# A change to a kernel

A Trainium2 kernel in raw Bass. Each change is traced through the code before it is run; then its result is given, and at the end why.

## The inputs

From the reference program:

~~~python
kernel_name = 'mk_flamingo_gated_d4_seqx_r8_f17b95'
~~~

The reference program's inputs, by name, type and shape:

~~~text
x: float32 [16, 64, 128]
ctx_1024: float32 [16, 64, 128]
mask_BxS_ff1: float32 [16, 64]
mask_BxS2_ik0: int32 [16, 64]
g_xattn: float32 [4]
g_ffn: float32 [4]
L0_ffn_gate_w: float32 [8, 128]
L0_ffn_gate_b: float32 [8]
L0_ffn_w1: float32 [8, 128, 512]
L0_ffn_b1: float32 [8, 512]
L0_ffn_w2: float32 [8, 512, 128]
L0_ffn_b2: float32 [8, 128]
L1_xattn_wq: float32 [128, 128]
L1_xattn_bq: float32 [128]
L1_xattn_wk: float32 [128, 128]
L1_xattn_bk: float32 [128]
L1_xattn_wv: float32 [128, 128]
L1_xattn_bv: float32 [128]
L1_xattn_wo: float32 [128, 128]
L1_xattn_bo: float32 [128]
L1_ffn_Wg: float32 [8, 128]
L1_ffn_W1: float32 [8, 352, 128]
L1_ffn_W2: float32 [8, 128, 352]
L1_ffn_W3: float32 [8, 352, 128]
L2_xattn_Ws: float32 [128, 128]
L2_xattn_W: float32 [128, 128]
L2_xattn_w: float32 [128, 1]
L2_xattn_b: float32 [1, 128]
L2_xattn_Wcw: float32 [1, 128]
L2_xattn_bcw: float32 [1]
L2_xattn_Wcb: float32 [1, 128]
L2_xattn_bcb: float32 [1]
L2_ffn_Wg: float32 [16, 128]
L2_ffn_W1: float32 [16, 128, 128]
L2_ffn_b1: float32 [16, 128]
L2_ffn_W2: float32 [16, 128, 128]
L2_ffn_b2: float32 [16, 128]
L2_ffn_W3: float32 [16, 128, 128]
L2_ffn_b3: float32 [16, 128]
L3_xattn_W_q: float32 [128, 128]
L3_xattn_W_k: float32 [128, 128]
L3_xattn_W_v: float32 [128, 128]
L3_xattn_W_o: float32 [128, 128]
L3_ffn_shared_up: float32 [1, 128, 512]
L3_ffn_shared_down: float32 [1, 512, 128]
L3_ffn_routed_up: float32 [8, 128, 512]
L3_ffn_routed_down: float32 [8, 512, 128]
L3_ffn_router_w: float32 [128, 8]
~~~

## The kernel

This version passes the check below. Parts that the changes do not touch are left out, as marked.

~~~python
from contextlib import ExitStack
import numpy as np
import concourse.bass as bass
from concourse import mybir
F32 = mybir.dt.float32
F32R = mybir.dt.float32r
BF16 = mybir.dt.bfloat16
I32 = mybir.dt.int32
ACT = mybir.ActivationFunctionType
ALU = mybir.AluOpType
AX = mybir.AxisListType.X
P = 128
B, S = 16, 64
T = B * S
TILES = T // P
HALF = T // 2
HT = TILES // 2
HEADS, HD = 16, 8
PAIRS = B // 2
EPS = 1e-5
DECAY = 0.9
NEG = -1e30
class Moe:
    def __init__(self, layer, experts, hidden, gated, unroll, topk, routed=None):
        self.layer, self.experts, self.gated, self.unroll, self.topk = layer, experts, gated, unroll, topk
        self.routed = routed or experts
        self.chunks = [(f, min(P, hidden - f)) for f in range(0, hidden, P)]
        self.n = len(self.chunks) * (2 if gated else 1)
        self.steps = self.n * unroll
        self.up = hidden * (2 if gated else 1)
        self.width = self.up + P * len(self.chunks)
        self.hidden = hidden
        self.total = self.n * experts
        self.bodies = -(-experts // unroll)
        self.loop_end = (experts - 2 * unroll) // unroll + 1
    def run(self, eng, body):
        body(0)
        if self.loop_end > 1:
            with eng.Fori(1, self.loop_end) as it:
                body(it)
        for it in range(max(self.loop_end, 1), self.bodies):
            body(it)
MOES = [
    Moe(0, 8, 512, False, 2, 2),
    Moe(1, 8, 352, True, 2, 2),
    Moe(2, 16, 128, True, 4, 4),
    Moe(3, 9, 512, False, 2, 2, routed=8),
]
def bcast(ap, dim, count):
    shape = list(ap.shape)
    return ap.unsqueeze(dim).broadcast_to(shape[:dim] + [count] + shape[dim:])
def flamingo(nc, a, out):
    ctx = ExitStack()
    with ctx:
        def sb(name, shape, dt=F32):
            return ctx.enter_context(nc.sbuf_tensor(name, shape, dt))
        def sem(name):
            return ctx.enter_context(nc.semaphore(name))
        x = sb("x", [P, T])
        n = sb("n", [P, T])
        n_hi = sb("n_hi", [P, T], F32R)
        n_lo = sb("n_lo", [P, T], F32R)
        xc = sb("xc", [P, T])
        sq = sb("sq", [P, T])
        diag = sb("diag", [P, T])
        ctxT = sb("ctxT", [P, T])
        kT = [sb("kT1", [P, T]), sb("kT3", [P, T])]
        vblk = [sb("vblk1", [P, B, 8, 18]), sb("vblk3", [P, B, 8, 18])]
        txt = sb("txt", [P, T])
        uv = sb("uv", [P, 2, S])
        work = sb("work", [P, 12 * T])
        wslot = max(m.width * m.unroll for m in MOES)
        w_f32 = sb("w_f32", [P, wslot])
        w_hi = sb("w_hi", [P, wslot], F32R)
        w_lo = sb("w_lo", [P, wslot], F32R)
        h_act = sb("h_act", [P, 2, T])
        h_hi = sb("h_hi", [P, 2, T], F32R)
        h_lo = sb("h_lo", [P, 2, T], F32R)
        g_sb = sb("g_sb", [P, 2, T])
        y_g = sb("y_g", [P, 2, T])
        ident = sb("ident", [P, P])
        ident16 = sb("ident16", [P, P], BF16)
        mean_w = sb("mean_w", [P, P])
        ones_w = sb("ones_w", [P, P])
        minus_half = sb("minus_half", [P, TILES])
        tg = sb("tg", [P, 8])
        rope = sb("rope", [P, 4, S])
        hmask = sb("hmask", [P, HEADS])
        perm = sb("perm", [P, P])
        sel = {8: sb("sel8", [P, 8, P], BF16), 16: sb("sel16", [P, 16, P], BF16)}
        revi = {8: sb("revi8", [P, 8]), 16: sb("revi16", [P, 16]), 4: sb("revi4", [P, 4])}
        wqk = sb("wqk", [P, 12, P])
        abias = sb("abias", [P, 7])
        l2w = sb("l2w", [P, 2, P])
        l2pad = sb("l2pad", [P, 63])
        l2uvpad = sb("l2uvpad", [P, 2, 62])
        l2b = sb("l2b", [P, 3])
        qmask = sb("qmask", [P, S], I32)
        mbias = sb("mbias", [P, 2, S])
        wg = [sb(f"wg{m.layer}", [P, m.routed]) for m in MOES]
        gb0 = sb("gb0", [P, 8])
        b1_0 = sb("b1_0", [P, 32])
        b2_0 = sb("b2_0", [P, 8])
        b1_2, b2_2, b3_2 = sb("b1_2", [P, 16]), sb("b2_2", [P, 16]), sb("b3_2", [P, 16])
        var_eps = sb("var_eps", [P, TILES])
        rstd = sb("rstd", [P, TILES])
        rt = {k: sb(f"rt_{k}", [P, TILES, 16]) for k in ("lg", "cur", "e", "a", "c", "s", "sg", "w")}
        rt_m = sb("rt_m", [P, 4, 4 * TILES])
        gsp = sb("gsp", [P, TILES, 3 * 16], BF16)
        gT = sb("gT", [P, T], BF16)
        mx = sb("mx", [P, 2, HEADS])
        rsum = sb("rsum", [P, 2, HEADS])
        ao = sb("ao", [P, 2, P])
        st2 = sb("st2", [P, 6, 8])
        ps = ctx.enter_context(nc.psum_tensor("ps", [P, 8, 512], F32))
        kexp = work[:, 0:8 * T].rearrange("p (r b h k) -> p r b h k", r=4, b=2, h=HEADS)
        s_sub = work[:, 8 * T:10 * T].rearrange("p (r c) -> p r c", r=2)
        p_exp, p_tr = y_g, g_sb
        qT, aoT = xc, sq
        PSUMS = 2 * T
# ... lines 121 to 132 left out
        mo = [{k: sem(f"m{m.layer}_{k}") for k in ["g_full", "gcp", "hid", "act", "hi", "h_ready", "h_used", "gate", "acc", "whu", "whd", "wlu", "wld"]
              + ["mul"] * m.gated + ["xn"] * (m.layer == 3)} for m in MOES]
        w_in = [[sem(f"w{m.layer}_in{u}") for u in range(m.unroll)] for m in MOES]
        s_out = sem("s_out")
        def linker(eng, s):
            count = [0]
            def link(ins):
                count[0] += 1
                ins.then_inc(s, 1)
                eng.wait_ge(s, count[0])
            return link
        def half(t):
            return slice(t * HALF, (t + 1) * HALF)
        def sum_of(g):
            b, f = g // 2, (g // 2) * S + 32 * (g % 2)
            return (sums[:, g % 3].rearrange("p (f s) -> p f s", s=S), bcast(xc[:, f:f + 32], 2, S), bcast(txt[:, b * S:(b + 1) * S], 1, 32))
        small = [
            (tg, "g_rows"), (ident, "c_ident"), (ident16, "c_ident16"), (rope, "c_rope"), (hmask, "c_hmask"), (perm, "c_perm"),
            (sel[8], "c_sel8"), (sel[16], "c_sel16"), (revi[8], "c_revi8"), (revi[16], "c_revi16"), (revi[4], "c_revi4"),
            (wqk, "w_attn"), (abias, "b_attn"), (l2w, "w_l2"), (l2pad, "w_l2pad"), (l2uvpad, "w_l2uv"), (l2b, "b_l2"), (qmask, "mask_rows"),
            (wg[0], "wg0"), (wg[1], "wg1"), (wg[2], "wg2"), (wg[3], "wg3"), (gb0, "gb0"), (b1_0, "b1_0"), (b2_0, "b2_0"),
            (b1_2, "b1_2"), (b2_2, "b2_2"), (b3_2, "b3_2"),
        ]
        SMALL = 16 * len(small)
        block = ctx.enter_context(nc.Block())
        @block.sync
        def _(sp):
            sp.dma_start(x[:, :], a["xT"]).then_inc(in_x, 16)
            sp.dma_start(ctxT[:, :], a["ctxT"]).then_inc(in_ctx, 16)
            for tile, name in small:
                dst = tile[:]
                sp.dma_start(dst, a[name]).then_inc(in_small, 16)
            def load(m, u, e, body):
                dst = w_f32[:, u * m.width:(u + 1) * m.width]
                src = a[f"w{m.layer}"][bass.ds(e, 1)].rearrange("e p w -> (e p) w")
                sp.dma_start(dst, src).then_inc(w_in[m.layer][u], 16)
            for m in MOES:
                if m.layer:
                    sp.wait_ge(mo[m.layer - 1]["wld"], MOES[m.layer - 1].experts)
                for u in range(m.unroll):
                    load(m, u, u, 0)
                def body(it):
                    for u in range(m.unroll):
                        if not isinstance(it, int) or (it + 1) * m.unroll + u < m.experts:
                            sp.wait_ge(mo[m.layer]["wld"], it * m.unroll + u + 1)
                            load(m, u, (it + 1) * m.unroll + u, it)
                m.run(sp, body)
# ... lines 180 to 184 left out
        def _(pe):
            def norm(j):
                for t in range(2):
# ... lines 188 to 192 left out
                    if j == 1 and t == 0:
                        pe.wait_ge(pre["uvcp"], 2)
                        pe.wait_ge(pre["txtcp"], 2)
                        pe.wait_ge(pre["vcp"], 8)
                    pe.matmul(ps[:, t], mean_w[:, :], x[:, half(t)], start=True, stop=True).then_inc(ln["mean"], 1)
                for t in range(2):
                    pe.wait_ge(ln["sq"], 2 * j + t + 1)
# ... lines 200 to 203 left out
                for t in range(2):
                    pe.wait_ge(ln["diag"], 2 * j + t + 1)
                    pe.matmul(ps[:, 4 + t], ones_w[:, :], diag[:, half(t)], start=True, stop=True).then_inc(ln["bc"], 1)
            def prepare():
                pe.wait_ge(in_ctx, 16)
                pe.wait_ge(in_small, SMALL)
                for i, w0 in enumerate((2, 8)):
                    for t in range(2):
# ... lines 212 to 214 left out
                        pe.matmul(ps[:, slot], wqk[:, w0], ctxT[:, half(t)], start=True, stop=True)
                        pe.matmul(ps[:, slot + 1], wqk[:, w0 + 1], ctxT[:, half(t)], start=True, stop=True).then_inc(pre["proj"], 1)
                for i, w0 in enumerate((4, 10)):
                    for q in range(4):
# ... lines 219 to 226 left out
                for t in range(2):
                    pe.matmul(ps[:, 6 + t], l2w[:, 0], ctxT[:, half(t)], start=True, stop=True).then_inc(pre["txt"], 1)
                pe.wait_ge(pre["k"], 4)
                for r in range(2):
# ... lines 231 to 235 left out
            def attention(i):
                w0 = 6 * i
                for t in range(2):
                    pe.wait_ge(ln["n"], 2 * (2, 6)[i] + t + 1)
                    pe.matmul(ps[:, 2 * t], wqk[:, w0], n[:, half(t)], start=True, stop=True)
                    pe.matmul(ps[:, 2 * t + 1], wqk[:, w0 + 1], n[:, half(t)], start=True, stop=True).then_inc(at["q"], 1)
                base = PAIRS * i
                def scores(p):
# ... lines 244 to 256 left out
                def turn(p):
                    g = base + p
                    pe.wait_ge(at["exp"], g + 1)
                    for hp in range(8):
                        if hp % 4 == 0 and g:
                            pe.wait_ge(at["trcp"], 2 * g - 1 + hp // 4)
                        mm = pe.transpose(ps[:, 4 + hp // 4, (hp % 4) * P:(hp % 4 + 1) * P],
                                          p_exp[:, p % 2, hp * P:(hp + 1) * P], ident[:, :])
                        if hp % 4 == 3:
                            mm.then_inc(at["tr"], 1)
                def values(p):
                    g = base + p
                    if g:
                        pe.wait_ge(at["ao"], g)
                    for hp in range(8):
                        if hp % 4 == 0:
                            pe.wait_ge(at["trcp"], 2 * g + 1 + hp // 4)
                        for b in range(2):
                            mm = pe.matmul(ps[b * S:(b + 1) * S, 6, hp * 18:(hp + 1) * 18],
                                           p_tr[:, p % 2, hp * P + b * S:hp * P + (b + 1) * S],
                                           vblk[i][:, 2 * p + b, hp], start=True, stop=True)
                    mm.then_inc(at["pv"], 1)
                def turn_out(p):
                    g = base + p
                    pe.wait_ge(at["ao"], g + 1)
                    if g:
                        pe.wait_ge(at["aocp"], g)
                    if p == HT:
                        pe.wait_ge(x_done[0], (3, 7)[i])
                    pe.transpose(ps[:, 7, 0:P], ao[:, p % 2], ident[:, :]).then_inc(at["aot"], 1)
                def project(t):
                    pe.wait_ge(at["aocp"], base + HT * (t + 1))
                    pe.wait_ge(pre["wo"], i + 1)
                    pe.matmul(ps[:, 7], wqk[:, w0 + 5], aoT[:, half(t)], start=True, stop=True).then_inc(at["proj"], 1)
                scores(0)
                for p in range(PAIRS):
# ... lines 293 to 302 left out
            def pair_sums():
                for t in range(2):
                    pe.wait_ge(ln["n"], 2 * 4 + t + 1)
                    pe.matmul(ps[:, t], l2w[:, 1], n[:, half(t)], start=True, stop=True).then_inc(x2["feat"], 1)
                for g in range(2 * B):
                    pe.wait_ge(x2["tanh"], g + 1)
# ... lines 309 to 312 left out
                for r in range(2):
                    pe.wait_ge(x2["d"], r + 1)
                    for t in range(2):
                        pe.matmul(ps[:, 2 * r + t], ones_w[:, :], (diag, sq)[r][:, half(t)], start=True, stop=True).then_inc(x2["bc"], 1)
            def moe(m):
                s, L = mo[m.layer], m.layer
                j, N, U, E = 2 * L + 1, m.n, m.unroll, m.routed
                def wap(w, u, lo, size, rows=P):
                    return w[0:rows, u * m.width + lo:u * m.width + lo + size]
                def products(dst, w, u, lo, size, rows, hi, low, first=True, last=True):
                    passes = [(w_hi, hi), (w_hi, low), (w_lo, hi)]
                    for c, (wt, mv) in enumerate(passes):
                        for i in range(len(dst)):
                            mm = pe.matmul(dst[i], wap(wt, u, lo, size, rows), mv[i],
                                           start=(first and c == 0), stop=(last and c == 2))
                    return mm
                def up(it, k):
                    u, sl, step = (k // N) % U, k % 2, it * m.steps + k
                    if k % N == 0:
                        pe.wait_ge(s["wlu"], it * U + k // N + 1)
                    if not (isinstance(it, int) and step < 2):
                        pe.wait_ge(s["mul" if m.gated else "act"], step - 1)
                    if not m.gated:
                        f, size = m.chunks[k % N]
# ... lines 337 to 344 left out
                def down(it, k):
                    u, sl, step = (k // N) % U, k % 2, it * m.steps + k
                    pe.wait_ge(s["h_ready"], step + 1)
                    if k % N == 0:
                        pe.wait_ge(s["wld"], it * U + k // N + 1)
                        if not (isinstance(it, int) and step == 0):
                            pe.wait_ge(s["gate"], it * U + k // N)
                    ci = (k % N) // 2 if m.gated else k % N
                    f, size = m.chunks[ci]
                    ts = [k % 2] if m.gated else [0, 1]
                    hv = [[h[0:size, sl, 0:HALF] if m.gated else h[0:size, sl, half(t)] for t in ts] for h in (h_hi, h_lo)]
                    products([ps[:, 4 + t] for t in ts], w_hi, u, m.up + ci * P, P, size, hv[0], hv[1],
                             first=(ci == 0), last=(ci == len(m.chunks) - 1)).then_inc(s["h_used"], 1)
                def spread(it, k):
                    e = it * U + k // N
                    if isinstance(it, int) and e == 0:
                        pe.wait_ge(once["gT"], m.layer + 1)
                    else:
                        pe.wait_ge(s["gcp"], e)
                    for t in range(2):
                        mm = pe.matmul(ps[:, 6 + t], sel[E][:, bass.ds(e, 1)].rearrange("p a c -> p (a c)"), gT[:, half(t)], start=True, stop=True)
                    mm.then_inc(s["g_full"], 1)
# ... lines 367 to 369 left out
                mm.then_inc(once["logit"], 1)
                pe.wait_ge(ln["lo"], 2 * L + 2)
                up(0, 0)
                up(0, 1)
                def body(it):
                    for k in range(m.steps):
                        if isinstance(it, int) and it * m.steps + k >= m.total:
                            break
                        if not isinstance(it, int) or it * m.steps + k + 2 < m.total:
                            up(it, k + 2)
                        if isinstance(it, int) and it == 0 and k == max(N - 2, 0):
                            pe.wait_ge(once["gsp"], m.layer + 1)
                            for c in range(TILES):
                                mm = pe.transpose(ps[0:3 * E, 7].bitcast(BF16)[:, c * P:(c + 1) * P], gsp[:, c, 0:3 * E], ident16[:, :])
                            mm.then_inc(once["gtr"], 1)
                        if k % N == N - 1 and not (isinstance(it, int) and it * U + k // N >= E):
                            spread(it, k)
                        down(it, k)
# ... lines 388 to 404 left out
        @block.scalar
        def _(act):
            link = linker(act, act_link)
            def norm(j):
                for t in range(2):
                    act.wait_ge(ln["xc"], 2 * j + t + 1)
                    act.activation(sq[:, half(t)], xc[:, half(t)], ACT.Square).then_inc(ln["sq"], 1)
            def split_hi(m, it, k):
                s, U = mo[m.layer], m.unroll
                u, e = k % U, it * U + k
                act.wait_ge(w_in[m.layer][u], 16 * (it + k // U + 1))
                if not (isinstance(it, int) and e < U):
                    act.wait_ge(s["h_used"], m.n * (e - U + 1))
                o = u * m.width
                act.copy(w_hi[:, o:o + m.up], w_f32[:, o:o + m.up]).then_inc(s["whu"], 1)
                act.copy(w_hi[:, o + m.up:o + m.width], w_f32[:, o + m.up:o + m.width]).then_inc(s["whd"], 1)
            def first_weights(m):
                if m.layer:
                    act.wait_ge(mo[m.layer - 1]["h_used"], MOES[m.layer - 1].total)
                for u in range(m.unroll):
                    split_hi(m, 0, u)
            def prepare():
                for t in range(2):
                    act.wait_ge(pre["txt"], t + 1)
                    act.copy(txt[:, half(t)], ps[:, 6 + t]).then_inc(pre["txtcp"], 1)
                for r in range(2):
                    act.wait_ge(pre["uv"], r + 1)
                    act.copy(uv[:, r], ps[:, r, 0:S]).then_inc(pre["uvcp"], 1)
            def attention(i):
                base = PAIRS * i
                def out_copy(p):
                    act.wait_ge(at["aot"], base + p + 1)
                    if i == 0:
                        ins = act.activation(aoT[:, p * P:(p + 1) * P], ps[:, 7, 0:P], ACT.Identity, bias=abias[:, 6:7])
                    else:
                        ins = act.copy(aoT[:, p * P:(p + 1) * P], ps[:, 7, 0:P])
                    ins.then_inc(at["aocp"], 1)
                for p in range(PAIRS):
                    act.wait_ge(at["sub"], base + p + 1)
                    if base + p >= 2:
                        act.wait_ge(at["tr"], 2 * (base + p) - 2)
                    act.activation(p_exp[:, p % 2], s_sub[:, p % 2], ACT.Exp).then_inc(at["exp"], 1)
                    for hh in range(2):
                        act.wait_ge(at["tr"], 2 * (base + p) + hh + 1)
                        if base + p >= 2:
                            act.wait_ge(at["pv"], base + p - 1)
                        act.copy(p_tr[:, p % 2, half(hh)], ps[:, 4 + hh]).then_inc(at["trcp"], 1)
                    if p:
                        out_copy(p - 1)
                out_copy(PAIRS - 1)
            def pair_sums():
                for g in range(2 * B):
                    s, v = ("sumB", g // 3 + 1) if g % 3 == 2 else ("sumA", g - g // 3 + 1)
                    act.wait_ge(x2[s], v)
                    if g >= 3:
                        act.wait_ge(x2["dot"], g - 2)
                    act.activation(tanhs[:, g % 3], sums[:, g % 3], ACT.Tanh).then_inc(x2["tanh"], 1)
                act.wait_ge(x2["soft"], 1)
                act.activation(h_act[:, 0, 0:512], h_act[:, 1, 0:512], ACT.Exp).then_inc(x2["exp"], 1)
                act.wait_ge(x2["wb"], 1)
                for r in range(2):
                    act.activation(st2[:, 4 + r], st2[:, 2 + r], ACT.Tanh, bias=l2b[:, 1 + r:2 + r]).then_inc(x2["tw"], 1)
            def moe(m):
                s, L = mo[m.layer], m.layer
                N, U, E = m.n, m.unroll, m.routed
                if L == 2:
                    act.wait_ge(once["logit"], m.layer + 1)
                    act.activation(rt["e"][:, :, 0:E], ps[:, 6, 0:TILES * E].rearrange("p (c e) -> p c e", e=E), ACT.Sigmoid).then_inc(once["e"], 1)
                else:
                    act.wait_ge(once["cur"], (1, 2, 0, 3)[m.layer])
                    act.activation(rt["e"][:, :, 0:E], rt["sg"][:, :, 0:E], ACT.Exp).then_inc(once["e"], 1)
                def hidden(it, k):
                    step, sl = it * m.steps + k, k % 2
                    act.wait_ge(s["hid"], step + 1)
                    if not (isinstance(it, int) and step < 2):
                        act.wait_ge(s["h_ready"], step - 1)
                    if m.gated:
                        size = m.chunks[(k % N) // 2][1]
                        kw = {"bias": b1_2[:, bass.ds(it * U + k // N, 1)]} if L == 2 else {}
                        act.activation(h_act[0:size, sl, 0:HALF], ps[0:size, 2 * sl], ACT.Silu, **kw).then_inc(s["act"], 1)
                    else:
                        kw = {"bias": b1_0[:, bass.ds(it * m.steps + k, 1)]} if L == 0 else {}
                        act.activation(h_act[:, sl], ps[:, 2 * sl:2 * sl + 2].rearrange("p a c -> p (a c)"), ACT.Gelu, **kw).then_inc(s["act"], 1)
                def gates(it, k):
                    e = it * U + k
                    act.wait_ge(s["g_full"], e + 1)
                    if not (isinstance(it, int) and e < 2):
                        act.wait_ge(s["gate"], e - 1)
                    act.copy(g_sb[:, k % 2], ps[:, 6:8].rearrange("p a c -> p (a c)")).then_inc(s["gcp"], 1)
                def after(it, k):
                    if isinstance(it, int) and it == 0 and k == max(N - 2, 0) + 2:
                        act.wait_ge(once["gtr"], m.layer + 1)
                        act.copy(gT[0:3 * E, :], ps[0:3 * E, 7].bitcast(BF16)).then_inc(once["gT"], 1)
                    e = (k - 2) // N if (k - 2) % N == N - 1 else None
                    if e is not None and not (isinstance(it, int) and not 0 <= it * U + e < E):
                        gates(it, e)
                    e = (k - 3) // N if (k - 3) % N == N - 1 else None
                    if e is not None and not (isinstance(it, int) and not U <= it * U + e + U < m.experts):
                        split_hi(m, it, e + U)
                def body(it):
                    for k in range(m.steps):
                        if not isinstance(it, int) or it * m.steps + k < m.total:
                            hidden(it, k)
                        after(it, k)
# ... lines 509 to 537 left out
        def _(dve):
            link = linker(dve, dve_link)
            def norm(j):
# ... lines 541 to 543 left out
                for t in range(2):
                    dve.wait_ge(ln["var"], 2 * j + t + 1)
                    dve.tensor_scalar(var_eps[:, t * HT:(t + 1) * HT], ps[:, 2 + t, 0:HT], EPS, None, ALU.add).then_inc(ln["eps"], 1)
                if j == 0:
                    dve.wait_ge(in_small, SMALL)
                for t in range(2):
                    dve.wait_ge(ln["rstd"], 2 * j + t + 1)
                    dve.tensor_tensor(diag[:, half(t)].rearrange("p (c k) -> p c k", k=P), bcast(ident[:, :], 1, HT),
                                      bcast(rstd[:, t * HT:(t + 1) * HT], 2, P), ALU.mult).then_inc(ln["diag"], 1)
                for t in range(2):
                    dve.wait_ge(ln["bc"], 2 * j + t + 1)
                    dve.tensor_tensor(n[:, half(t)], xc[:, half(t)], ps[:, 4 + t], ALU.mult).then_inc(ln["n"], 1)
                if j % 2:
                    i = j // 2
                    for t in range(2):
                        dve.wait_ge(ln["n"], 2 * j + t + 1)
                        dve.tensor_copy(n_hi[:, half(t)], n[:, half(t)]).then_inc(ln["hi"], 1)
                        dve.wait_ge(ln["hi"], 2 * i + t + 1)
                        dve.tensor_tensor(n_lo[:, half(t)], n[:, half(t)], n_hi[:, half(t)].bitcast(F32), ALU.subtract).then_inc(ln["lo"], 1)
            def rotate(dst, t, banks, tab, bias):
                v = dst[:, half(t)].rearrange("p (b s) -> p b s", s=S)
                tmp = h_act[:, t, 0:HALF].rearrange("p (b s) -> p b s", s=S)
                b0 = abias[:, bias:bias + 1] if bias is not None else 0.0
                b1 = abias[:, bias + 1:bias + 2] if bias is not None else 0.0
                dve.scalar_tensor_tensor(v, ps[:, banks].rearrange("p (b s) -> p b s", s=S), b0, bcast(rope[:, tab], 1, 8), ALU.add, ALU.mult)
                link(dve.scalar_tensor_tensor(tmp, ps[:, banks + 1].rearrange("p (b s) -> p b s", s=S), b1, bcast(rope[:, tab + 1], 1, 8), ALU.add, ALU.mult))
                return dve.tensor_tensor(v, v, tmp, ALU.add)
            def prepare():
                for i in range(2):
                    for t in range(2):
                        dve.wait_ge(pre["proj"], 2 * i + t + 1)
                        rotate(kT[i], t, 2 * t, 2, 2 if i == 0 else None).then_inc(pre["k"], 1)
                for i in range(2):
                    for q in range(4):
# ... lines 578 to 585 left out
            def attention(i):
                base = PAIRS * i
                for t in range(2):
                    dve.wait_ge(at["q"], 2 * i + t + 1)
                    rotate(qT, t, 2 * t, 0, 0 if i == 0 else None).then_inc(at["qT"], 1)
                def soft(p):
                    g = base + p
                    dve.wait_ge(at["sc"], g + 1)
                    sc = ps[:, 2 * (p % 2):2 * (p % 2) + 2].rearrange("p a (h k) -> p (a h) k", k=S)
                    dve.tensor_reduce(mx[:, p % 2], sc, AX, ALU.max).then_inc(at["max"], 1)
                    dve.wait_ge(at["max"], g + 1)
                    if g >= 2:
                        dve.wait_ge(at["exp"], g - 1)
                    dve.tensor_tensor(s_sub[:, p % 2].rearrange("p (h k) -> p h k", k=S), sc, bcast(mx[:, p % 2], 2, S),
                                      ALU.subtract).then_inc(at["sub"], 1)
                def output(p):
                    g = base + p
                    dve.wait_ge(at["pv"], g + 1)
                    o = ps[:, 6, 0:144].rearrange("p (h c) -> p h c", c=9)
                    link(dve.reciprocal(rsum[:, p % 2], o[:, :, 8]))
                    if g >= 2:
                        dve.wait_ge(at["aot"], g - 1)
                    dve.tensor_tensor(ao[:, p % 2].rearrange("p (h d) -> p h d", d=HD), o[:, :, 0:HD], bcast(rsum[:, p % 2], 2, HD),
                                      ALU.mult).then_inc(at["ao"], 1)
                def update(t):
                    dve.wait_ge(at["proj"], 2 * i + t + 1)
                    bo = abias[:, 5:6] if i == 0 else 0.0
                    dve.scalar_tensor_tensor(x[:, half(t)], ps[:, 7], bo, x[:, half(t)], ALU.add, ALU.add).then_inc(x_done[t], 1)
                soft(0)
                for p in range(PAIRS):
# ... lines 616 to 621 left out
            def pair_sums():
                for t in range(2):
                    dve.wait_ge(x2["feat"], t + 1)
                    dve.tensor_scalar(xc[:, half(t)], ps[:, t], l2b[:, 0:1], None, ALU.add).then_inc(x2["fb"], 1)
                dve.wait_ge(x2["fb"], 2)
                for g in range(2 * B):
                    if g % 3 == 2:
                        continue
                    if g >= 3:
                        dve.wait_ge(x2["tanh"], g - 2)
                    dve.tensor_tensor(*sum_of(g), ALU.add).then_inc(x2["sumA"], 1)
                dve.wait_ge(x2["dot"], 2 * B)
                r3 = h_act[:, 1, 0:512].rearrange("p (f s) -> p f s", s=S)
# ... lines 635 to 649 left out
                for r in range(2):
                    link(dve.tensor_scalar(st2[:, 2 + r], st2[:, 4 + r], tg[:, 2:3], None, ALU.mult))
                    dve.tensor_tensor((diag, sq)[r][:, :].rearrange("p (c f) -> p c f", f=8), bcast(perm[:, :], 2, 8),
                                      bcast(st2[:, 2 + r], 1, P), ALU.mult).then_inc(x2["d"], 1)
                for t in range(2):
                    dve.wait_ge(x2["bc"], t + 1)
                    dve.tensor_tensor(xc[:, half(t)], n[:, half(t)], ps[:, t], ALU.mult).then_inc(x2["mb"], 1)
                for t in range(2):
                    dve.wait_ge(x2["bc"], t + 3)
                    dve.wait_ge(x2["mb"], t + 1)
                    link(dve.tensor_tensor(xc[:, half(t)], xc[:, half(t)], ps[:, 2 + t], ALU.add))
                    dve.tensor_tensor(x[:, half(t)], x[:, half(t)], xc[:, half(t)], ALU.add).then_inc(x_done[t], 1)
            def top(cur, count, width, big, chosen):
                m0, m1 = rt_m[:, 0, 0:TILES], rt_m[:, 1, 0:TILES]
                eq, c = rt["a"][:, :, 0:width], rt["c"][:, :, 0:width]
                for r in range(count):
                    link(dve.tensor_reduce(m0, cur, AX, ALU.max))
                    link(dve.tensor_tensor(eq, cur, bcast(m0, 2, width), ALU.is_equal))
                    link(dve.tensor_tensor(eq, eq, bcast(revi[width][:, :], 1, TILES), ALU.mult))
                    link(dve.tensor_reduce(m1, eq, AX, ALU.max))
                    link(dve.tensor_tensor(c, eq, bcast(m1, 2, width), ALU.is_equal))
                    link(dve.scalar_tensor_tensor(cur, c, -big, cur, ALU.mult, ALU.add))
                link(dve.tensor_scalar(chosen, cur, -big / 2, None, ALU.is_lt))
            def route(m):
# ... lines 674 to 693 left out
                link(dve.tensor_scalar(inv, inv, tg[:, 4 + L:5 + L], 2.5 if L == 2 else 1.0, ALU.mult, ALU.mult))
                dve.tensor_tensor(w, w, bcast(inv, 2, E), ALU.mult).then_inc(once["w"], 1)
            def moe(m):
                s, L = mo[m.layer], m.layer
                N, U, E = m.n, m.unroll, m.routed
                lg = ps[:, 6, 0:TILES * E].rearrange("p (c e) -> p c e", e=E)
                cur = rt["cur"][:, :, 0:E]
                if L == 0:
                    dve.wait_ge(once["logit"], m.layer + 1)
                    link(dve.tensor_tensor(rt["lg"][:, :, 0:E], lg, bcast(gb0[:, :], 1, TILES), ALU.add))
                    lg = rt["lg"][:, :, 0:E]
                if L != 2:
                    dve.wait_ge(once["logit"], m.layer + 1)
                    link(dve.tensor_reduce(rt_m[:, 3, 0:TILES], lg, AX, ALU.max))
                    dve.tensor_tensor(rt["sg"][:, :, 0:E], lg, bcast(rt_m[:, 3, 0:TILES], 2, E), ALU.subtract).then_inc(once["cur"], 1)
                    dve.wait_ge(once["cur"], (1, 2, 0, 3)[m.layer])
                    link(dve.tensor_copy(cur, rt["sg"][:, :, 0:E]))
                route(m)
                if L == 3:
                    dve.scalar_tensor_tensor(x[:, :], n[:, :], tg[:, 7:8], x[:, :], ALU.mult, ALU.add).then_inc(s["xn"], 1)
                def split(it, k):
                    step, sl = it * m.steps + k, k % 2
                    dve.wait_ge(s["act"], step + 1)
                    if m.gated:
                        size = m.chunks[(k % N) // 2][1]
                        ha = h_act[0:size, sl, 0:HALF]
                        b3 = b3_2[:, bass.ds(it * U + k // N, 1)] if L == 2 else 0.0
                        dve.scalar_tensor_tensor(ha, ps[0:size, 2 * sl + 1], b3, ha, ALU.add, ALU.mult).then_inc(s["mul"], 1)
                        dve.wait_ge(s["mul"], step + 1)
                        hi, lo = h_hi[0:size, sl, 0:HALF], h_lo[0:size, sl, 0:HALF]
                    else:
                        ha, hi, lo = h_act[:, sl], h_hi[:, sl], h_lo[:, sl]
                    if not (isinstance(it, int) and step < 2):
                        dve.wait_ge(s["h_used"], step - 1)
                    dve.tensor_copy(hi, ha).then_inc(s["hi"], 1)
                    dve.wait_ge(s["hi"], step + 1)
                    dve.tensor_tensor(lo, ha, hi.bitcast(F32), ALU.subtract).then_inc(s["h_ready"], 1)
                def gate(it, k):
                    e = it * U + k
                    yy, dst = ps[:, 4:6].rearrange("p a c -> p (a c)"), y_g[:, k % 2]
                    dve.wait_ge(s["h_used"], N * (e + 1))
                    if not (isinstance(it, int) and e < 2):
                        dve.wait_ge(s["acc"], e - 1)
                    if isinstance(it, int) and e >= E:
                        dve.tensor_scalar(dst, yy, tg[:, 4 + L:5 + L], None, ALU.mult).then_inc(s["gate"], 1)
                        return
                    dve.wait_ge(s["gcp"], e + 1)
                    b2 = {0: b2_0, 2: b2_2}.get(L)
                    if b2 is not None:
                        dve.scalar_tensor_tensor(dst, yy, b2[:, bass.ds(e, 1)], g_sb[:, k % 2], ALU.add, ALU.mult).then_inc(s["gate"], 1)
                    else:
                        dve.tensor_tensor(dst, yy, g_sb[:, k % 2], ALU.mult).then_inc(s["gate"], 1)
                def body(it):
                    for k in range(m.steps):
                        if isinstance(it, int) and it * m.steps + k >= m.total:
                            break
                        split(it, k)
                        if (k - 1) % N == N - 1 and not (isinstance(it, int) and it * m.steps + k < N):
                            gate(it, (k - 1) // N)
                m.run(dve, body)
                gate(m.bodies - 1, (m.experts - 1) % U)
            dve.memset(mean_w[:, :], 1.0 / P)
            dve.memset(ones_w[:, :], 1.0)
            dve.memset(minus_half[:, :], -0.5)
            dve.memset(gT[:, :], 0.0).then_inc(consts, 1)
# ... lines 759 to 767 left out
            dve.wait_ge(pre["kv"], 1)
            dve.tensor_tensor_scan(h_act[:, 1], h_act[:, 0], diag[:, :], 0.0, ALU.mult, ALU.add).then_inc(pre["scan"], 1)
            norm(0)
            dve.wait_ge(pre["scan"], 1)
            dve.wait_ge(tg_ready, 1)
            for t in range(2):
                dve.wait_ge(ln["n"], t + 1)
                link(dve.scalar_tensor_tensor(n[:, half(t)], n[:, half(t)], tg[:, 0:1], h_act[:, 1, half(t)], ALU.mult, ALU.mult))
                dve.tensor_tensor(x[:, half(t)], x[:, half(t)], n[:, half(t)], ALU.add).then_inc(x_done[t], 1)
            dve.tensor_scalar(wqk[:, 5], wqk[:, 5], tg[:, 1:2], None, ALU.mult).then_inc(pre["wo"], 1)
            dve.tensor_scalar(wqk[:, 11], wqk[:, 11], tg[:, 3:4], None, ALU.mult).then_inc(pre["wo"], 1)
            dve.wait_ge(pre["wo"], 2)
            prepare()
# ... lines 781 to 794 left out
            attention(1)
            norm(7)
            moe(MOES[3])
        @block.gpsimd
        def _(pool):
            link = linker(pool, pool_link)
            def norm(j):
                for t in range(2):
                    r = slice(t * HT, (t + 1) * HT)
                    pool.wait_ge(ln["eps"], 2 * j + t + 1)
                    pool.tensor_tensor(rstd[:, r], var_eps[:, r], minus_half[:, r], ALU.pow).then_inc(ln["rstd"], 1)
            def split_lo(m, it, k):
                s, U = mo[m.layer], m.unroll
                u, e = k % U, it * U + k
                o = u * m.width
                for hi, lo, c0, c1 in (("whu", "wlu", 0, m.up), ("whd", "wld", m.up, m.width)):
                    pool.wait_ge(s[hi], e + 1)
                    pool.tensor_tensor(w_lo[:, o + c0:o + c1], w_f32[:, o + c0:o + c1], w_hi[:, o + c0:o + c1].bitcast(F32),
                                       ALU.subtract).then_inc(s[lo], 1)
            def first_weights(m):
                for u in range(m.unroll):
                    split_lo(m, 0, u)
            def expand_keys(i, p):
                g = PAIRS * i + p
                if p >= 4:
                    pool.wait_ge(at["sc"], g - 3)
                src = kT[i][:, p * P:(p + 1) * P].rearrange("p (b k) -> p b k", b=2)
                for b in range(2):
                    ins = pool.tensor_tensor(kexp[:, p % 4, b], bcast(src[:, b], 1, HEADS), bcast(hmask[:, :], 2, S), ALU.mult)
                ins.then_inc(at["kexp"], 1)
            def pair_sums():
                pool.wait_ge(x2["fb"], 2)
                for g in range(2, 2 * B, 3):
                    if g >= 3:
                        pool.wait_ge(x2["tanh"], g - 2)
                    pool.tensor_tensor(*sum_of(g), ALU.add).then_inc(x2["sumB"], 1)
            def gate_parts(m):
                s, E = mo[m.layer], m.routed
                w = rt["w"][:, :, 0:E]
                part = [gsp[:, :, r * E:(r + 1) * E] for r in range(3)]
                pool.wait_ge(once["w"], m.layer + 1)
                link(pool.tensor_copy(part[0], w))
                link(pool.tensor_tensor(w, w, part[0], ALU.subtract))
                link(pool.tensor_copy(part[1], w))
                link(pool.tensor_tensor(w, w, part[1], ALU.subtract))
                pool.tensor_copy(part[2], w).then_inc(once["gsp"], 1)
            def moe(m):
# ... lines 842 to 845 left out
                def accumulate(it, k):
                    e = it * U + k
                    pool.wait_ge(s["gate"], e + 1)
                    if not (isinstance(it, int) and e == 0):
                        pool.wait_ge(s["acc"], e)
                    if isinstance(it, int) and e == m.experts - 1:
                        for t in range(2):
                            pool.tensor_tensor(x[:, half(t)], x[:, half(t)], y_g[:, k % 2, half(t)], ALU.add).then_inc(x_done[t], 1)
                    else:
                        pool.tensor_tensor(x[:, :], x[:, :], y_g[:, k % 2], ALU.add).then_inc(s["acc"], 1)
                def body(it):
                    for k in range(U):
                        if isinstance(it, int) and it * U + k >= m.experts:
                            break
                        accumulate(it, k)
                        if not isinstance(it, int) or it * U + k + U < m.experts:
                            split_lo(m, it, k + U)
# ... lines 863 to 890 left out
def constants():
# ... lines 892 to 894 left out
    for e in (8, 16):
# ... lines 896 to 899 left out
        c[f"c_revi{e}"] = np.tile(np.arange(e, 0, -1, dtype=np.float32), (P, 1))
    c["c_revi4"] = np.tile(np.arange(4, 0, -1, dtype=np.float32), (P, 1))
# ... lines 902 to 918 left out
    c["c_perm"] = perm
    return c
def kernel(**inputs):
    import concourse.bacc as bacc
    from concourse.bass_utils import run_bass_kernel_spmd
    i = {k: np.asarray(v) for k, v in inputs.items()}
    f = np.ascontiguousarray
    arr = constants()
    arr["xT"] = f(i["x"].reshape(T, P).T)
    arr["ctxT"] = f(i["ctx_1024"].reshape(T, P).T)
    arr["g_rows"] = f(np.tile(np.concatenate([i["g_xattn"], i["g_ffn"]])[None, :], (P, 1)))
    def chunked(w):
        e, h, d = w.shape
        c = -(-h // P)
        w = np.concatenate([w, np.zeros((e, c * P - h, d), w.dtype)], axis=1)
        return w.reshape(e, c, P, d).transpose(0, 2, 1, 3).reshape(e, P, c * d)
    def tr(w):
        return w.transpose(0, 2, 1)
    arr["w0"] = f(np.concatenate([i["L0_ffn_w1"], chunked(i["L0_ffn_w2"])], axis=2))
    arr["w1"] = f(np.concatenate([tr(i["L1_ffn_W1"]), tr(i["L1_ffn_W3"]), chunked(tr(i["L1_ffn_W2"]))], axis=2))
    arr["w2"] = f(np.concatenate([tr(i["L2_ffn_W1"]), tr(i["L2_ffn_W3"]), chunked(tr(i["L2_ffn_W2"]))], axis=2))
    up3 = np.concatenate([i["L3_ffn_routed_up"], i["L3_ffn_shared_up"]], axis=0)
    dn3 = np.concatenate([i["L3_ffn_routed_down"], i["L3_ffn_shared_down"]], axis=0)
    arr["w3"] = f(np.concatenate([up3, chunked(dn3)], axis=2))
    arr["wg0"], arr["wg1"], arr["wg2"] = f(i["L0_ffn_gate_w"].T), f(i["L1_ffn_Wg"].T), f(i["L2_ffn_Wg"].T)
    arr["wg3"] = f(i["L3_ffn_router_w"])
    arr["gb0"] = f(np.tile(i["L0_ffn_gate_b"][None, :], (P, 1)))
    arr["b1_0"] = f(i["L0_ffn_b1"].reshape(8, 4, P).transpose(2, 0, 1).reshape(P, 32))
    arr["b2_0"], arr["b1_2"], arr["b2_2"], arr["b3_2"] = (f(i[k].T) for k in ("L0_ffn_b2", "L2_ffn_b1", "L2_ffn_b2", "L2_ffn_b3"))
    swap = np.arange(P) ^ 1
    def six(wq, wk, wv, wo):
        return [wq.T, wq[swap].T, wk.T, wk[swap].T, wv.T, wo.T]
    arr["w_attn"] = f(np.stack(six(*(i[f"L1_xattn_{k}"] for k in ("wq", "wk", "wv", "wo")))
                               + six(*(i[f"L3_xattn_W_{k}"] for k in "qkvo")), axis=1))
    bq, bk = i["L1_xattn_bq"], i["L1_xattn_bk"]
    arr["b_attn"] = f(np.stack([bq, bq[swap], bk, bk[swap], i["L1_xattn_bo"], i["L1_xattn_bo"], i["L1_xattn_bv"]], axis=1))
    arr["w_l2"] = f(np.stack([i["L2_xattn_Ws"], i["L2_xattn_W"]], axis=1))
    pad = np.zeros((P, 63), np.float32)
    pad[:, 31] = i["L2_xattn_w"][:, 0]
    arr["w_l2pad"] = pad
    uvp = np.zeros((P, 2, 62), np.float32)
    for r, k in enumerate(("L2_xattn_Wcw", "L2_xattn_Wcb")):
        uvp[:, r, 30:32] = i[k][0][:, None]
    arr["w_l2uv"] = uvp
    one = lambda v: np.broadcast_to(v.reshape(1), (P,))
    arr["b_l2"] = f(np.stack([i["L2_xattn_b"][0], one(i["L2_xattn_bcw"]), one(i["L2_xattn_bcb"])], axis=1))
    mask = i["mask_BxS2_ik0"].astype(np.int32)
    arr["mask_rows"] = f(np.tile(np.repeat(mask, 2, axis=0), (4, 1)))
    nc = bacc.Bacc("TRN2", target_bir_lowering=False, num_devices=1)
    aps = {k: nc.dram_tensor(f"in_{k}", v.shape, mybir.dt.from_np(v.dtype), kind="ExternalInput").ap() for k, v in arr.items()}
    out = nc.dram_tensor("out_xT", (P, T), F32, kind="ExternalOutput").ap()
# ... lines 970 to 973 left out
~~~

## The check

Each version is built for the chip and then run in the instruction-level simulator with its race detector on. The run must end, and the outputs must be finite and agree with the reference within bounds. A version can fail by a data race, a semaphore race, a deadlock, NaN or inf, wrong values, a read of memory that it has not written, or a refusal by the build. The simulator fills memory that was never written with NaN and refuses most reads of bytes that still belong to an earlier tile. The race detector takes semaphore waits and drains, with what follows from them, as order. Queue order serves between TensorE's matmuls and transposes, except in the row-tile case below; on another engine it does not order a compute instruction's write after an earlier compute instruction's read, whatever the distance. It also counts as data races, when nothing orders them, two engines on one PSUM bank and 32-partition quadrant, reads included; two matmuls from different row tiles of one tiling mode into one bank and quadrant; and two Pool instructions in which different Q7 cores both read or both write the same 16 partitions, the cores being counted from each operand's start partition. A wait on an engine's compute instruction covers its earlier compute instructions. Most reads of SBUF or PSUM bytes last written under another tensor's name are refused, padding included.

## Change 1, to the kernel above

~~~diff
--- before.py
+++ after.py
@@ -21,14 +21,16 @@
 DECAY = 0.9
 NEG = -1e30
 class Moe:
-    def __init__(self, layer, experts, hidden, gated, unroll, topk, routed=None):
+    def __init__(self, layer, experts, hidden, gated, unroll, topk, routed=None, biases=0):
+        self.biases = biases
         self.layer, self.experts, self.gated, self.unroll, self.topk = layer, experts, gated, unroll, topk
         self.routed = routed or experts
         self.chunks = [(f, min(P, hidden - f)) for f in range(0, hidden, P)]
         self.n = len(self.chunks) * (2 if gated else 1)
         self.steps = self.n * unroll
         self.up = hidden * (2 if gated else 1)
-        self.width = self.up + P * len(self.chunks)
+        self.split = self.up + P * len(self.chunks)
+        self.width = self.split + biases
         self.hidden = hidden
         self.total = self.n * experts
         self.bodies = -(-experts // unroll)
@@ -41,9 +43,9 @@
         for it in range(max(self.loop_end, 1), self.bodies):
             body(it)
 MOES = [
-    Moe(0, 8, 512, False, 2, 2),
+    Moe(0, 8, 512, False, 2, 2, biases=5),
     Moe(1, 8, 352, True, 2, 2),
-    Moe(2, 16, 128, True, 4, 4),
+    Moe(2, 16, 128, True, 4, 4, biases=3),
     Moe(3, 9, 512, False, 2, 2, routed=8),
 ]
 def bcast(ap, dim, count):
@@ -73,6 +75,7 @@
         w_f32 = sb("w_f32", [P, wslot])
         w_hi = sb("w_hi", [P, wslot], F32R)
         w_lo = sb("w_lo", [P, wslot], F32R)
+        w_bias = sb("w_bias", [P, 4, 5])
         h_act = sb("h_act", [P, 2, T])
         h_hi = sb("h_hi", [P, 2, T], F32R)
         h_lo = sb("h_lo", [P, 2, T], F32R)
@@ -99,9 +102,6 @@
         mbias = sb("mbias", [P, 2, S])
         wg = [sb(f"wg{m.layer}", [P, m.routed]) for m in MOES]
         gb0 = sb("gb0", [P, 8])
-        b1_0 = sb("b1_0", [P, 32])
-        b2_0 = sb("b2_0", [P, 8])
-        b1_2, b2_2, b3_2 = sb("b1_2", [P, 16]), sb("b2_2", [P, 16]), sb("b3_2", [P, 16])
         var_eps = sb("var_eps", [P, TILES])
         rstd = sb("rstd", [P, TILES])
         rt = {k: sb(f"rt_{k}", [P, TILES, 16]) for k in ("lg", "cur", "e", "a", "c", "s", "sg", "w")}
@@ -150,8 +150,7 @@
             (tg, "g_rows"), (ident, "c_ident"), (ident16, "c_ident16"), (rope, "c_rope"), (hmask, "c_hmask"), (perm, "c_perm"),
             (sel[8], "c_sel8"), (sel[16], "c_sel16"), (revi[8], "c_revi8"), (revi[16], "c_revi16"), (revi[4], "c_revi4"),
             (wqk, "w_attn"), (abias, "b_attn"), (l2w, "w_l2"), (l2pad, "w_l2pad"), (l2uvpad, "w_l2uv"), (l2b, "b_l2"), (qmask, "mask_rows"),
-            (wg[0], "wg0"), (wg[1], "wg1"), (wg[2], "wg2"), (wg[3], "wg3"), (gb0, "gb0"), (b1_0, "b1_0"), (b2_0, "b2_0"),
-            (b1_2, "b1_2"), (b2_2, "b2_2"), (b3_2, "b3_2"),
+            (wg[0], "wg0"), (wg[1], "wg1"), (wg[2], "wg2"), (wg[3], "wg3"), (gb0, "gb0"),
         ]
         SMALL = 16 * len(small)
         block = ctx.enter_context(nc.Block())
@@ -417,7 +416,13 @@
                     act.wait_ge(s["h_used"], m.n * (e - U + 1))
                 o = u * m.width
                 act.copy(w_hi[:, o:o + m.up], w_f32[:, o:o + m.up]).then_inc(s["whu"], 1)
-                act.copy(w_hi[:, o + m.up:o + m.width], w_f32[:, o + m.up:o + m.width]).then_inc(s["whd"], 1)
+                if m.biases:
+                    act.copy(w_hi[:, o + m.up:o + m.split], w_f32[:, o + m.up:o + m.split])
+                    if not (isinstance(it, int) and e < U):
+                        act.wait_ge(s["gate"], e - U + 1)
+                    act.copy(w_bias[:, u, 0:m.biases], w_f32[:, o + m.split:o + m.width]).then_inc(s["whd"], 1)
+                else:
+                    act.copy(w_hi[:, o + m.up:o + m.split], w_f32[:, o + m.up:o + m.split]).then_inc(s["whd"], 1)
             def first_weights(m):
                 if m.layer:
                     act.wait_ge(mo[m.layer - 1]["h_used"], MOES[m.layer - 1].total)
@@ -476,14 +481,16 @@
                 def hidden(it, k):
                     step, sl = it * m.steps + k, k % 2
                     act.wait_ge(s["hid"], step + 1)
+                    if m.biases and k % N == 0:
+                        act.wait_ge(s["whd"], it * U + k // N + 1)
                     if not (isinstance(it, int) and step < 2):
                         act.wait_ge(s["h_ready"], step - 1)
                     if m.gated:
                         size = m.chunks[(k % N) // 2][1]
-                        kw = {"bias": b1_2[:, bass.ds(it * U + k // N, 1)]} if L == 2 else {}
+                        kw = {"bias": w_bias[:, (k // N) % U, 0:1]} if L == 2 else {}
                         act.activation(h_act[0:size, sl, 0:HALF], ps[0:size, 2 * sl], ACT.Silu, **kw).then_inc(s["act"], 1)
                     else:
-                        kw = {"bias": b1_0[:, bass.ds(it * m.steps + k, 1)]} if L == 0 else {}
+                        kw = {"bias": w_bias[:, (k // N) % U, k % N:k % N + 1]} if L == 0 else {}
                         act.activation(h_act[:, sl], ps[:, 2 * sl:2 * sl + 2].rearrange("p a c -> p (a c)"), ACT.Gelu, **kw).then_inc(s["act"], 1)
                 def gates(it, k):
                     e = it * U + k
@@ -717,7 +724,7 @@
                     if m.gated:
                         size = m.chunks[(k % N) // 2][1]
                         ha = h_act[0:size, sl, 0:HALF]
-                        b3 = b3_2[:, bass.ds(it * U + k // N, 1)] if L == 2 else 0.0
+                        b3 = w_bias[:, k // N, 1:2] if L == 2 else 0.0
                         dve.scalar_tensor_tensor(ha, ps[0:size, 2 * sl + 1], b3, ha, ALU.add, ALU.mult).then_inc(s["mul"], 1)
                         dve.wait_ge(s["mul"], step + 1)
                         hi, lo = h_hi[0:size, sl, 0:HALF], h_lo[0:size, sl, 0:HALF]
@@ -738,9 +745,8 @@
                         dve.tensor_scalar(dst, yy, tg[:, 4 + L:5 + L], None, ALU.mult).then_inc(s["gate"], 1)
                         return
                     dve.wait_ge(s["gcp"], e + 1)
-                    b2 = {0: b2_0, 2: b2_2}.get(L)
-                    if b2 is not None:
-                        dve.scalar_tensor_tensor(dst, yy, b2[:, bass.ds(e, 1)], g_sb[:, k % 2], ALU.add, ALU.mult).then_inc(s["gate"], 1)
+                    if m.biases:
+                        dve.scalar_tensor_tensor(dst, yy, w_bias[:, k % U, m.biases - 1:m.biases], g_sb[:, k % 2], ALU.add, ALU.mult).then_inc(s["gate"], 1)
                     else:
                         dve.tensor_tensor(dst, yy, g_sb[:, k % 2], ALU.mult).then_inc(s["gate"], 1)
                 def body(it):
@@ -807,7 +813,7 @@
                 s, U = mo[m.layer], m.unroll
                 u, e = k % U, it * U + k
                 o = u * m.width
-                for hi, lo, c0, c1 in (("whu", "wlu", 0, m.up), ("whd", "wld", m.up, m.width)):
+                for hi, lo, c0, c1 in (("whu", "wlu", 0, m.up), ("whd", "wld", m.up, m.split)):
                     pool.wait_ge(s[hi], e + 1)
                     pool.tensor_tensor(w_lo[:, o + c0:o + c1], w_f32[:, o + c0:o + c1], w_hi[:, o + c0:o + c1].bitcast(F32),
                                        ALU.subtract).then_inc(s[lo], 1)
@@ -934,17 +940,18 @@
         return w.reshape(e, c, P, d).transpose(0, 2, 1, 3).reshape(e, P, c * d)
     def tr(w):
         return w.transpose(0, 2, 1)
-    arr["w0"] = f(np.concatenate([i["L0_ffn_w1"], chunked(i["L0_ffn_w2"])], axis=2))
+    def col(v):
+        return v.reshape(v.shape[0], -1, P).transpose(0, 2, 1)
+    arr["w0"] = f(np.concatenate([i["L0_ffn_w1"], chunked(i["L0_ffn_w2"]), col(i["L0_ffn_b1"]), col(i["L0_ffn_b2"])], axis=2))
     arr["w1"] = f(np.concatenate([tr(i["L1_ffn_W1"]), tr(i["L1_ffn_W3"]), chunked(tr(i["L1_ffn_W2"]))], axis=2))
-    arr["w2"] = f(np.concatenate([tr(i["L2_ffn_W1"]), tr(i["L2_ffn_W3"]), chunked(tr(i["L2_ffn_W2"]))], axis=2))
+    arr["w2"] = f(np.concatenate([tr(i["L2_ffn_W1"]), tr(i["L2_ffn_W3"]), chunked(tr(i["L2_ffn_W2"])),
+                                 col(i["L2_ffn_b1"]), col(i["L2_ffn_b3"]), col(i["L2_ffn_b2"])], axis=2))
     up3 = np.concatenate([i["L3_ffn_routed_up"], i["L3_ffn_shared_up"]], axis=0)
     dn3 = np.concatenate([i["L3_ffn_routed_down"], i["L3_ffn_shared_down"]], axis=0)
     arr["w3"] = f(np.concatenate([up3, chunked(dn3)], axis=2))
     arr["wg0"], arr["wg1"], arr["wg2"] = f(i["L0_ffn_gate_w"].T), f(i["L1_ffn_Wg"].T), f(i["L2_ffn_Wg"].T)
     arr["wg3"] = f(i["L3_ffn_router_w"])
     arr["gb0"] = f(np.tile(i["L0_ffn_gate_b"][None, :], (P, 1)))
-    arr["b1_0"] = f(i["L0_ffn_b1"].reshape(8, 4, P).transpose(2, 0, 1).reshape(P, 32))
-    arr["b2_0"], arr["b1_2"], arr["b2_2"], arr["b3_2"] = (f(i[k].T) for k in ("L0_ffn_b2", "L2_ffn_b1", "L2_ffn_b2", "L2_ffn_b3"))
     swap = np.arange(P) ^ 1
     def six(wq, wk, wv, wo):
         return [wq.T, wq[swap].T, wk.T, wk[swap].T, wv.T, wo.T]
~~~

### Trace

1. Hunks in order.
 - `Moe`: new `biases`; `split` is the old width and `width = split + biases`. `MOES`: 5 for layer 0, 3 for layer 2.
 - New SBUF tensor `w_bias` [P, 4, 5]; five bias tensors and their five entries in `small` go.
 - `split_hi`: for bias layers the down copy loses its increment, a wait on `gate` is added, and a copy into `w_bias` carries `whd`.
 - `hidden`: a wait on `whd` at `k % N == 0`; bias operands from `w_bias`.
 - DVE `split` and `gate`: b3 and b2 from `w_bias`.
 - `split_lo`: second range ends at `m.split`.
 - Host: `col`, new `w0` and `w2`; old bias arrays go.

2. Widths. Layer 0: up 512, split 1024, width 1029, two slots 2058. Layer 1: 704 + 384 = 1088, two slots 2176. Layer 2: 256 + 128 + 3 = 387, four slots 1548. Layer 3: 2048. `wslot` stays 2176, so every slot fits. `w_bias` adds 80 bytes per partition while 88 fp32 columns (352 bytes) leave; space shrinks. Slot starts such as 1029 and 387 are odd in elements but multiples of 4 bytes, which is the SBUF alignment rule the Trainium skill (SBUF page) gives. It states no stricter rule for float32r.

3. Host layout. b1 of layer 0 is reshaped to (8, 4, 128) and transposed to (8, 128, 4): column c holds chunk c, as the old `transpose(2, 0, 1)` did. b2 lands at column 4, and `biases - 1` is 4. Layer 2 packs b1, b3, b2 at 0, 1, 2; the readers use `0:1`, `1:2` and `2:3`. All three match. The weights in front keep offsets 0..`split`, so PE's `m.up + ci * P` still points at the down weights. The DRAM row and `w_f32[:, u * m.width:(u + 1) * m.width]` both have the new width.

4. Does the unsignalled down copy into `w_hi` still reach its readers? Pool runs `pool.wait_ge(s[hi], e + 1)` with `whd`, now raised by the next ACT copy. A wait on an engine's compute instruction covers its earlier compute instructions, so `w_hi` is complete. PE takes `wld` from Pool. There is one `whd` increment per expert in both branches, so counts are unchanged.

5. Can the SP reload overwrite bias columns in `w_f32` before the bias copy reads them? `load` waits for `wld` at the old expert's count, Pool raised `wld` after `whd`, and `whd` comes from the bias copy. The read is finished. The bias columns arrive in the same DMA as the weights, guarded by `w_in` at 16 times the full count.

6. Is `w_bias` written before ACT reads it? At expert e, `hidden` waits for `whd >= e + 1`. Layer 0 (N 4, U 2): `split_hi` for expert 2 is at k = 6 of trip 0, and its first hidden step is 8. In trip 1, k = 2 gives `(k - 3) // N = -1`, index 1, expert 3, first hidden step 12 while this is step 10. Last trip 3: k = 2 is step 26, expert 7, used from step 28. Layer 2 (N 2, U 4): expert 4 is split at step 4 and used at 8; expert 15 at step 26, used at 30. The split always precedes its wait on the ACT queue, so the self-wait can be met. Later chunks of the expert follow that same wait.

7. DVE reads. `split` waits `act >= step + 1`; that activation was issued after ACT passed its `whd` wait, so b3 is ordered. `w_bias[:, k // N, 1:2]` uses k from 0 to 7 with N 2, slots 0..3. `gate` is called with k = -1 at trip starts: `-1 % U` is 3 for layer 2 and 1 for layer 0, the slots of the preceding expert. The tail gate has k = U - 1. It follows a `split` that waited on `act` beyond expert e, or the expert's last step in the tail, so b2 is visible.

8. Overwriting a `w_bias` slot. The new copy for e' = e + U waits `gate >= e + 1`. That covers the b2 read and earlier DVE b3 reads. ACT's own activation reads need more than queue order: every activation of expert e raised `act`, DVE waited for it in `split` before `gate`, and ACT then waits on `gate`. The read-to-write chain is closed. Different slots are different bytes.

9. First weights of layer 2 skip the gate wait. Could layer 0's last reads still be open? `first_weights` waits for layer 1's `h_used` total. Those products depend on a norm of x, which follows layer 0's last `accumulate` and thus gate 7. Parts of norm are left out, but `x_done` is raised by that accumulate and layer 1 needs the resulting x. Layers 1 and 3 do not touch `w_bias`.

10. Does the new gate wait make a cycle? ACT issues `split_hi` for e + U after step N(e+1)+2. DVE issues gate e after split step N(e+1), needing `h_used >= N(e+1)`, `gcp >= e + 1` and `acc >= e - 1`. ACT issues `gates` for e at step N(e+1)+1, ahead of the wait. `h_used` needs the down products of expert e and its ups, whose weights were split before. Numbers, layer 0, e = 0: gcp copy at step 5, wait at step 6, gate after DVE split 4. `acc >= e - 1` needs accumulate e - 2, and Pool's intervening `split_lo` calls go no further than expert e - 3 + U, needing gate e - 3. PE's `up` for expert e + 1 waits on `wlu` from a Pool split that sits behind accumulate e + 1 - U, needing gate e + 1 - U: at most gate e - 1. All dependencies point backwards. In the final trip of layer 0, expert 7 waits for gate >= 6, gate of expert 5 after step 24, while ACT is at 26.

11. `gate` value in a loop trip: `it * U + k' - U + 1`; layer 2, trip 1, k = 0 gives k' = 2, expert 6, wait for 3, that is expert 2's gate, after DVE step 6; ACT is at step 8. Good. The tail calls of ACT are left out; no printed change touches them.

12. Removed loads: `SMALL` is computed from `len(small)`, and waits use it, so the total falls by 80 on both sides. No printed line still names `b1_0`, `b2_0`, `b1_2`, `b2_2` or `b3_2`. The bias operands are [P, 1] fp32 in SBUF, legal for ACT and as a DVE pointer scalar.

13. Weighing: no fault stands. The riskiest new access is the rewrite of a `w_bias` slot while activations and DVE may read it; `act.wait_ge(s["gate"], e - U + 1)` together with DVE's wait on `act` closes it, and `act.wait_ge(s["whd"], ...)` closes the read after write. The residual doubt is the odd float32r slot starts and the unseen lines. The forecast is a pass.

Verdict before the run: it passes the check (chance of passing: 90 in 100).

### Result

The version passed the check.

## Why change 1 passed

A near version failed with a data race:

~~~text
RaceCondition: Single-core race (core 0)
READ(w_bias) without proper synchronization with prior op WRITE(w_bias) which is Activation instruction #29, but this READ is only synchronized with Activation instructions through #27.
Prior Instruction I-3354 : ACT TensorCopy wait:S[m0_gate]>=1 out=[dt.float32@w_bias_set:[[20, 128], [1, 5]]] in=[dt.float32@w_f32_set+1024:[[2176, 128], [1, 5]]]  update:S[m0_whd]++1
Current Instruction I-3371 : ACT Activation wait:S[m0_h_ready]>=R[Activation_tmp_3368] out=[dt.float32@h_act_set:[[2048, 128], [1, 1024]]] in=[dt.float32@ps_set:[[4096, 128], [1, 1024]], dt.float32@w_bias_set:[[20, 128], [1, 1]], 1, 0] func=ActivationFunctionType.Gelu  update:S[m0_act]++1
~~~

From that version to this one:

~~~diff
--- before.py
+++ after.py
@@ -482,4 +482,6 @@
                     step, sl = it * m.steps + k, k % 2
                     act.wait_ge(s["hid"], step + 1)
+                    if m.biases and k % N == 0:
+                        act.wait_ge(s["whd"], it * U + k // N + 1)
                     if not (isinstance(it, int) and step < 2):
                         act.wait_ge(s["h_ready"], step - 1)
~~~

The weakest place is ACT reading back what ACT itself wrote. `split_hi` copies the biases into `w_bias`, and later `hidden` uses them as the activation's `bias`. Both instructions sit on ACT's queue, yet the near version's message refuses that order, so the checker's rule is that a same-engine read-after-write off TensorE needs a wait or an explicit drain.

I-3354 waits for `m0_gate` >= 1 and reads `w_f32` at +1024, so it is expert 2's bias copy into slot 0. The reader, I-3371, is a Gelu, likely the loop body's first step, which is step 8 on trip 1.

Its other waits stop short of the copy. `hid` follows PE's `up`, which waits for `wlu`, and Pool raises that after `whu`. `whu` comes from the first of the three copies in `split_hi`. That fits the message: covered through #27, while the bias copy is #29. That #27 is the up copy is likely, not printed.

The passing version adds `act.wait_ge(s["whd"], it * U + k // N + 1)` at `k % N == 0`. At step 8 this asks for `whd` >= 3, which is raised by that very bias copy. Later chunks of the expert follow the same wait. DVE's readers inherit it through `act`. The reverse direction, rewriting the slot, is held by `act.wait_ge(s["gate"], e - U + 1)`.

The trace in hindsight. Step 6 decided it. It set the `whd` wait against the bias copy, with expert 2 split at step 6 and first used at step 8, and step 13 names that wait as closing the read after write. The recount of widths, split points, gate values and slots holds.

Step 13 ranked the slot rewrite as the riskiest access and the read after write second; the near run shows that the second fails when its line is missing.

Step 9 leaned partly on left-out norm lines and step 11 left ACT's tail calls open. The pass settles both for the checker, along with the doubt about slot starts at odd element offsets. Behaviour on a chip was not run.

To carry over. When a change makes an engine read a small operand that the same engine wrote shortly before, find the wait on that write's own increment or on a later compute instruction's of that engine, or an explicit drain; a chain through another semaphore may cover only an earlier copy of the same group.
